# A change to a kernel

A Trainium2 kernel in raw Bass. Each change is traced through the code before it is run; then its result is given, and at the end why.

## The inputs

From the reference program:

~~~python
kernel_name = 'mk_xattn_ffn_d1_seqx_r8_a7a450'
~~~

The reference program's inputs, by name, type and shape:

~~~text
x: float32 [16, 128, 256]
ctx_1024: float32 [16, 128, 128]
L0_xattn_Wq: float32 [256, 2048]
L0_xattn_Wk: float32 [128, 2048]
L0_xattn_Wv: float32 [128, 2048]
L0_xattn_Wo: float32 [2048, 256]
L0_xattn_gq: float32 [128]
L0_xattn_gk: float32 [128]
L0_ffn_w_gate: float32 [1024, 256]
L0_ffn_w_up: float32 [1024, 256]
L0_ffn_w_down: float32 [256, 1024]
L0_ffn_ln_weight: float32 [1024]
~~~

## The kernel

This version passes the check below. Parts that the changes do not touch are left out, as marked.

~~~python
from contextlib import ExitStack
import concourse.bass as bass
from concourse import mybir
from concourse.alu_op_type import AluOpType as ALU
F32 = mybir.dt.float32
F16 = mybir.dt.float16
ACT = mybir.ActivationFunctionType
AX_X = mybir.AxisListType.X
P = 128
B, SQ, DM = 16, 128, 256
SKV, CD = 128, 128
H, D = 16, 128
INNER = H * D
FF = 1024
KT = DM // P
G, HG = 4, 4
GW = HG * D
NT = B * G
FJ = FF // P
ATT_EPS = 1e-5
LN_EPS = 1e-5
Q_EPS = 1e-5
RMS_EPS = 1e-6
TINY = 1e-15
ROUND = 12582912.0
TOP = 4096.0
H_SCALE = 256.0
Q_SHIFT = 2.0 ** -13
SQ_SHIFT = 2.0 ** -21
K_SCALE = 256.0
P_SCALE = 32768.0
O_SHIFT = 2.0 ** -12
AT_SSQ, AT_S, AT_X, AT_O, AT_E = 1, 3, 4, 6, 7
AT_T, AT_GU, AT_HT, AT_DN = 1, 2, 5, 6
FFN_AT = NT + AT_O - AT_GU
F_CHUNKS = 12
FW = 3 * KT * FF // F_CHUNKS
PREP_AT = NT
LN_FIRST = (PREP_AT - AT_E - 1) // G
XB = 4
W_CHUNKS = 6
A_AT = {1: (0, 4), 2: (4, 8)}
LN_AT = {"start": (0, 2), 0: (2, 4), 3: (4, 6), 4: (6, 7), 5: (7, 8)}
LN_BANK = (0, 1, 2, 3, 0, 1, 2, 0)
SLOTS = 4
def build_program(nc, x, ctx, ctxT, wq, wk, wvT, wo, gq, gk, wgT, wuT, wdT, lnw, out):
    stack = ExitStack()
    with stack:
        def sb(name, shape, dt=F32):
            return stack.enter_context(nc.sbuf_tensor(name, shape, dt))
        def pb(name, shape, dt=F32):
            return stack.enter_context(nc.psum_tensor(name, shape, dt))
        def sem(name):
            return stack.enter_context(nc.semaphore(name))
# ... lines 55 to 62 left out
        wq_f = stage[:, 0:KT * INNER].rearrange("p (k n) -> p k n", k=KT)
        wk_f = stage[:, KT * INNER:6144]
        raw = sb("raw", [P, 4096])
        cT_f = raw[:, 0:B * SKV]
        c_f = raw[:, B * SKV:4096].rearrange("p (b n) -> p b n", b=B)
        work = sb("work", [P, 8 * GW])
        wvo = sb("wvo", [P, 6144])
        A_f = wvo[:, H * CD:6144].rearrange("p (h n) -> p h n", h=H)
        wvT_f = wvo[:, 0:H * CD].rearrange("p (h c) -> p h c", h=H)
        wo_f = wvo[:, H * CD:6144].rearrange("p (h n) -> p h n", h=H)
        ident = sb("ident", [P, P], F16)
        ones = sb("ones", [P, 2], F16)
# ... lines 75 to 78 left out
        mv = sb("mv", [P, B, 2])
        rstd = sb("rstd", [P, B])
        negh = sb("negh", [P, 16])
        amax = sb("amax", [P, 4])
# ... lines 83 to 102 left out
        qhl = sb("qhl", [P, 4, 2, GW], F16)
        qsq = work[:, 2 * GW:4 * GW].rearrange("p (s n) -> p s n", s=2)
        qshl = sb("qshl", [P, 2, 2, GW], F16)
        smax = sb("smax", [P, 2, HG])
        nbias = sb("nbias", [P, 2, HG])
        pe = work[:, 4 * GW:6 * GW].rearrange("p (s n) -> p s n", s=2)
        psm = sb("psm", [P, 2, HG])
        rinv = sb("rinv", [P, 2, HG])
        pss = sb("pss", [P, 2, HG])
        phl = sb("phl", [P, 2, 2, GW], F16)
        pT = sb("pT", [P, 2, 2, GW], F16)
        hf = work[:, 0:XB * DM].rearrange("p (s n) -> p s n", s=XB)
        hf_late = wvo[:, 0:2 * XB * DM].rearrange("p (s n) -> p s n", s=2 * XB)
        def hf_of(b):
            return hf[:, b % XB, :] if b < 2 * XB else hf_late[:, b - 2 * XB, :]
        ohl = sb("ohl", [P, 2, 2, GW], F16)
        KQ = pb("KQ", [P, 2 * GW])
        SO = pb("SO", [P, 2 * GW])
        QB = KQ[:, GW:2 * GW]
        SB, OB = SO[:, 0:GW], SO[:, GW:2 * GW]
        TK = pb("TK", [P, 2 * GW], F16)
        EB = pb("EB", [P, 512])
        TM = pb("TM", [P, 2 * GW])
        TPf, MB = TM[:, 0:GW], TM[:, GW:2 * GW]
        TKf = TK[:, :].bitcast(F32)
        KB = (KQ[:, 0:GW], TKf)
# ... lines 129 to 131 left out
        wq_in = [sem(f"wq_in{i}") for i in range(KT)]
        wk_in = sem("wk_in")
        cT_in = sem("cT_in")
        c_in = sem("c_in")
        wvo_in = sem("wvo_in")
# ... lines 137 to 181 left out
        nb_ok = sem("nb_ok")
        exp_ok = sem("exp_ok")
        rinv_ok = sem("rinv_ok")
        pss_ok = sem("pss_ok")
        phi_ok = sem("phi_ok")
        plo_ok = sem("plo_ok")
        pT_in = [sem(f"pT_in{i}") for i in range(2)]
        o_ps = sem("o_ps")
        ohi_ok = sem("ohi_ok")
        olo_ok = sem("olo_ok")
        e_ps = sem("e_ps")
        x1_ok = sem("x1_ok")
        absum = sb("absum", [P, 3])
        wmean = sb("wmean", [P, 3])
        winv = sb("winv", [P, F_CHUNKS])
        roundc = sb("roundc", [P, 1])
        nroundc = sb("nroundc", [P, 1])
        tern = raw[:, 0:3072].bitcast(F16)
        wgq = tern[:, 0:2048].rearrange("p (k n) -> p k n", k=KT)
        wuq = tern[:, 2048:4096].rearrange("p (k n) -> p k n", k=KT)
        wdq = tern[:, 4096:6144].rearrange("p (j n) -> p j n", j=FJ)
        lnr = raw[:, 3072:4096]
        fbuf = wqs[:, :, :, :].rearrange("p a k n -> p (a k n)").bitcast(F32)
        fx, fxr, fo = (fbuf[:, i * 2 * DM:(i + 1) * 2 * DM].rearrange("p (s n) -> p s n", s=2)
                       for i in range(3))
        fxT = fbuf[:, 7 * DM:8 * DM].bitcast(F16).rearrange("p (s k n) -> p s k n", s=2, k=KT)
        fvar = sb("fvar", [P, B])
        fnm = sb("fnm", [P, B])
        xam, xcl, xin, xsc, hss, hva, hrr, ham, hcl, hin, hfa, hcd = (
            sb(n, [P, SLOTS, 1]) for n in ("xam", "xcl", "xin", "xsc", "hss", "hva", "hrr", "ham", "hcl",
                                           "hin", "hfa", "hcd"))
        xcg = sb("xcg", [P, SLOTS, 2])
        def slots(ap, n):
            return ap.rearrange("p (s n) -> p s n", s=n)
        hh = slots(work[:, 0:2 * FF], 2)
        sil = work[:, 2 * FF:3 * FF]
        hqT = work[:, 3 * FF:4 * FF].bitcast(F16).rearrange("p (s j n) -> p s j n", s=2, j=FJ)
        hw = slots(stage[:, 0:2 * FF], 2)
        hr = slots(stage[:, 2 * FF:4 * FF], 2)
        hjunk = slots(stage[:, 5 * FF:6 * FF].bitcast(F16), 2)
        wsum_ok = sem("wsum_ok")
        wgs_ok = sem("wgs_ok")
        wscl_ok = sem("wscl_ok")
        wr_ok = sem("wr_ok")
        wcl_ok = sem("wcl_ok")
        wc_ok = sem("wc_ok")
        lnr_in = sem("lnr_in")
        f_st = sem("f_st")
        f_va = sem("f_va")
        f_rs = sem("f_rs")
        f_nm = sem("f_nm")
        f_fx = sem("f_fx")
        f_xm = sem("f_xm")
        f_xc = sem("f_xc")
        f_xi = sem("f_xi")
        f_sx = sem("f_sx")
        f_xr = sem("f_xr")
        f_xT_ps = sem("f_xT_ps")
        f_xT = sem("f_xT")
        f_gu = sem("f_gu")
        f_sil = sem("f_sil")
        f_hh = sem("f_hh")
        f_sq = sem("f_sq")
        f_va2 = sem("f_va2")
        f_hw = sem("f_hw")
        f_rr = sem("f_rr")
        f_hm = sem("f_hm")
        f_hc = sem("f_hc")
        f_hi = sem("f_hi")
        f_s2 = sem("f_s2")
        f_hr = sem("f_hr")
        f_hT_ps = sem("f_hT_ps")
        f_hT = sem("f_hT")
        f_y = sem("f_y")
        f_out = sem("f_out")
        stored = [sem(f"stored{i}") for i in range(2)]
        block = stack.enter_context(nc.Block())
        def straight(step, lo, hi):
            for s in range(lo, hi):
                step(s // G, s % G)
        def steps(eng, step, ffn):
            straight(step, 0, 2 * G)
            with eng.Fori(2, 2 + F_CHUNKS) as b:
                for g in range(G):
                    step(b, g)
            straight(step, G * (2 + F_CHUNKS), FFN_AT)
            for s in range(G):
                step((FFN_AT + s) // G, (FFN_AT + s) % G)
                ffn(0, s)
            straight(ffn, G, 2 * G)
            with eng.Fori(2, B // G) as b:
                for g in range(G):
                    ffn(b, g)
            straight(ffn, B, B + AT_DN)
        def live(b, g, off, n=NT):
            return not isinstance(b, int) or 0 <= G * b + g - off < n
        def now(b, g):
            return G * b + g if isinstance(b, int) else -1
        def batch(b, g, off):
            return b + (g - off) // G
        def need(eng, s, b, g, off, back=0):
            k = g - off + 1 - back
            if isinstance(b, int):
                if G * b + k > 0:
                    eng.wait_ge(s, G * b + k)
            else:
                eng.wait_ge(s, b * G + k)
        def need_dma(eng, s, b, g, off, back=0):
            k = g - off - back
            if isinstance(b, int):
                if G * b + k >= 0:
                    eng.wait_ge(s, 16 * ((G * b + k) // 2 + 1))
            else:
                eng.wait_ge(s, b * (8 * G) + 16 * (k // 2 + 1))
        def pairs(matmul, out, left, right, start, stop):
            for n, (i, j) in enumerate(((0, 0), (0, 1), (1, 0))):
                last = matmul(out, lhsT=left(i), rhs=right(j), start=start and n == 0, stop=stop and n == 2)
            return last
        def heads(ap):
            return ap.rearrange("p (h n) -> p h n", h=HG)
        def spread(ap, n):
            return ap.rearrange("p (h a) -> p h a", a=1).to_broadcast([P, HG, n])
        def part(n, c):
            return lambda i: (wks[:, i, c] if n == "k" else wqs[:, i, :, c])
        def group_cols(g):
            return slice(g * GW, (g + 1) * GW)
        splits = [(lambda i: cTs[:, i, 0:512], cT_f[:, 0:512], 1)]
        for g in range(G):
            splits.append((part("k", group_cols(g)), wk_f[:, group_cols(g)], 2))
            splits.append((part("q", group_cols(g)), wq_f[:, :, group_cols(g)], 0))
        def c_cols(g):
            return lambda i: cTs[:, i, group_cols(g)]
        for g in range(1, G):
            splits.append((c_cols(g), cT_f[:, group_cols(g)], 1))
        SPLIT_AT = {"start": (0, 5), 0: (5, 7), 1: (7, 9), 4: (9, 10), 5: (10, 11), 6: (11, 12)}
        W_SPLIT, CT_SPLIT = 9, 12
        ln_parts = (slice(0, LN_FIRST), slice(LN_FIRST, B))
        @block.sync
        def _(sp):
            def x_load(i):
                c = slice(XB * i, XB * i + XB)
                sp.dma_start(xs[:, c, :], x[c].rearrange("b p n -> p b n")).then_inc(x_in[i], 16)
            x_load(0)
            sp.dma_start(wk_f, wk).then_inc(wk_in, 16)
            sp.dma_start(wq_f[:, 1, :], wq[P:2 * P]).then_inc(wq_in[1], 16)
            x_load(1)
            sp.dma_start(wo_f, wo.rearrange("(h d) n -> d h n", d=D)).then_inc(wvo_in, 16)
            sp.dma_start(c_f, ctx.rearrange("b p n -> p b n")).then_inc(c_in, 16)
            x_load(2)
            x_load(3)
            for t in range(NT + 4):
                if t == 3:
                    sp.wait_ge(w_lo, W_SPLIT)
                    for c, n, w in ((0, KT, wgT), (2048, KT, wuT), (4096, FJ, wdT)):
                        sp.dma_start(stage[:, c:c + 2048].rearrange("p (k n) -> p k n", k=n),
                                     w.rearrange("(k p) n -> p k n", p=P)).then_inc(ffn_in, 16)
                if t == 12:
                    sp.wait_ge(w_lo, CT_SPLIT)
                    sp.wait_ge(c_lo, B // XB)
                    sp.dma_start(lnr, lnw.to_broadcast([P, FF])).then_inc(lnr_in, 16)
                if t >= 4:
                    k = t - 4
                    sp.wait_ge(plo_ok, k + 1)
                    if k >= 2:
                        sp.wait_ge(o_ps, k - 1)
                    sp.dma_start_transpose(pT[:, k % 2, :, :].rearrange("p a (h n) -> p (a h) n", h=HG),
                                           phl[:, k % 2, :, :].rearrange("p a n -> p (a n)")).then_inc(pT_in[k % 2], 16)
                if 1 <= t <= NT:
                    k = t - 1
                    sp.wait_ge(klo_ok, k + 1)
                    if k >= 2:
                        sp.wait_ge(s_ps, k - 1)
                    sp.dma_start_transpose(kT[:, k % 2, :, :].rearrange("p a (h n) -> p (a h) n", h=HG),
                                           khl[:, k % 2, :, :].rearrange("p a n -> p (a n)")).then_inc(kT_in[k % 2], 16)
            for t in range(B):
                sp.wait_ge(f_out, t + 1)
                sp.dma_start(out[t], fo[:, t % 2, :]).then_inc(stored[t % 2], 16)
            for i in range(2):
                sp.wait_ge(stored[i], 16 * B // 2)
        @block.gpsimd
        def _(pool):
            pool.memset(ident[:, :], 0.0).then_inc(pchain, 1)
            pool.memset(ident_f[:, :], 0.0).then_inc(pchain, 1)
            pool.memset(negh[:, :], -0.5).then_inc(consts, 1)
            pool.memset(ones[:, :], 1.0).then_inc(consts, 1)
            pool.memset(ones_f[:, :], 1.0).then_inc(consts, 1)
            pool.memset(roundc[:, :], ROUND).then_inc(consts, 1)
            pool.memset(nroundc[:, :], -ROUND).then_inc(consts, 1)
            pool.memset(kqe[:, :, :], 1.0).then_inc(consts, 1)
            pool.wait_ge(pchain, 2)
            for eye in (ident, ident_f):
                pool.affine_select(out=eye[:, :], in_=eye[:, :], compare_op=ALU.not_equal, fill=1.0,
                                   base=0, pattern=[[-1, P]], channel_multiplier=1).then_inc(consts, 1)
            pool.wait_ge(consts, 8)
            def roots(lo, hi):
                pool.wait_ge(stats, hi)
                c = slice(XB * lo, XB * hi)
                pool.tensor_tensor(rstd[:, c], rstd[:, c], negh[:, c], ALU.pow).then_inc(rstd_ok, 1)
            roots(0, 1)
            roots(1, 2)
            def c_low(i):
                c = slice(XB * i, XB * i + XB)
                pool.wait_ge(c_hi, i + 1)
                pool.tensor_tensor(cs[:, 1, c, :], c_f[:, c, :], cs[:, 0, c, :], ALU.subtract).then_inc(c_lo, 1)
            def ffn_roots(i):
                c = ln_parts[i]
                pool.wait_ge(f_va, i + 1)
                pool.tensor_tensor(fvar[:, c], fvar[:, c], negh[:, c], ALU.pow).then_inc(f_rs, 1)
            def step(b, g):
                if live(b, g, AT_X):
                    s = (g - AT_X) % 2
                    need(pool, rinv_ok, b, g, AT_X)
                    need_dma(pool, pT_in[s], b, g, AT_X, 2)
                    pool.tensor_tensor(heads(phl[:, s, 0, :]), heads(pe[:, s, :]), spread(rinv[:, s, :], SKV),
                                       ALU.mult).then_inc(phi_ok, 1)
                if live(b, g, 0):
                    s = g % 2
                    need(pool, qsq_ok, b, g, 0)
                    need(pool, ssq_ps, b, g, 0, 2)
                    pool.tensor_tensor(qshl[:, s, 1, :], qsq[:, s, :], qshl[:, s, 0, :],
                                       ALU.subtract).then_inc(qslo_ok, 1)
                if live(b, g, 0, NT + 1):
                    if live(b, g, 0):
                        need(pool, kse_ok, b, g, 0)
                    need(pool, qse_ok, b, g, 1)
                    need(pool, klo_ok, b, g, 0, 4)
                    need(pool, exp_ok, b, g, 0, 5)
                    pool.tensor_tensor(rkq[:, g % 4, :], kqe[:, g % 2, :], negh[:, 0:2 * HG],
                                       ALU.pow).then_inc(root_ok, 1)
                if now(b, g) in range(1, 1 + B // XB):
                    c_low(g - 1 if b == 0 else 3)
                if now(b, g) == 2:
                    roots(2, B // XB)
                if now(b, g) == PREP_AT:
                    ffn_roots(0)
            def ffn(b, g):
                if now(b, g) == 3:
                    pool.wait_ge(lnr_in, 16)
                    pool.wait_ge(wc_ok, F_CHUNKS)
                if now(b, g) == G:
                    ffn_roots(1)
                if live(b, g, 3, B):
                    s, r = (g - 3) % 2, (g - 3) % SLOTS
                    need(pool, f_hh, b, g, 3)
                    need(pool, f_hr, b, g, 3, 2)
                    pool.tensor_tensor(hw[:, s, :], hh[:, s, :], lnr, ALU.mult).then_inc(f_hw, 1)
                    need(pool, f_va2, b, g, 3)
                    need(pool, f_s2, b, g, 3, 4)
                    pool.tensor_tensor(hrr[:, r, :], hva[:, r, :], negh[:, 0:1],
                                       ALU.pow).then_inc(f_rr, 1)
            steps(pool, step, ffn)
        @block.scalar
        def _(act):
            act.dma_start(cT_f, ctxT).then_inc(cT_in, 16)
            act.dma_start(gqk[:, 0:1], gq).then_inc(g_in, 16)
            act.dma_start(gqk[:, 1:2], gk).then_inc(g_in, 16)
            act.dma_start(wq_f[:, 0, :], wq[0:P]).then_inc(wq_in[0], 16)
            act.dma_start(wvT_f, wvT.rearrange("(h d) c -> d h c", d=D)).then_inc(wvo_in, 16)
            def copy_scaled(o, i, s):
                return act.activation(o, i, ACT.Copy, scale=s)
            def ln_high(at):
                for i in range(*LN_AT.get(at, (0, 0))):
                    act.wait_ge(hT_ps, i + 1)
                    act.copy(hT[:, 0, :, 2 * i * SQ:(2 * i + 2) * SQ],
                             LN_banks[LN_BANK[i]].rearrange("p (k n) -> p k n", k=KT)).then_inc(hhi_ok, 1)
            ln_high("start")
            act.wait_ge(scales_ok, 1)
            def split(at):
                for dst, src, n in splits[slice(*SPLIT_AT.get(at, (0, 0)))]:
                    copy_scaled(dst(0), src, scl[:, n:n + 1]).then_inc(w_hi, 1)
            split("start")
            def c_high(i):
                c = slice(XB * i, XB * i + XB)
                act.wait_ge(c_in, 16)
                copy_scaled(cs[:, 0, c, :], c_f[:, c, :], scl[:, 1:2])
                copy_scaled(c_f[:, c, :], c_f[:, c, :], scl[:, 1:2]).then_inc(c_hi, 1)
            def A_out(at):
                for i in range(*A_AT.get(at, (0, 0))):
                    act.wait_ge(A_ps, i + 1)
                    act.copy(A_f[:, 2 * i:2 * i + 2, :],
                             A_banks[i % 4].rearrange("p (h n) -> p h n", h=2)).then_inc(A_cp, 1)
            def step(b, g):
                ln_high(now(b, g) - 1 if now(b, g) > 0 else None)
                if live(b, g, AT_X):
                    s = (g - AT_X) % 2
                    need(act, nb_ok, b, g, AT_X)
                    need(act, plo_ok, b, g, AT_X, 2)
                    for h in range(HG):
                        c = slice(h * SKV, (h + 1) * SKV)
                        ins = act.activation(pe[:, s, c], SB[:, c], ACT.Exp,
                                             scale=rkq[:, (g - AT_X + 1) % 4, HG + h:HG + h + 1],
                                             bias=nbias[:, s, h:h + 1], accum_out=psm[:, s, h:h + 1])
                    ins.then_inc(exp_ok, 1)
                if live(b, g, 0):
                    s = g % 2
                    need(act, q_ps, b, g, 0)
                    need(act, ssq_ps, b, g, 0, 2)
                    act.activation(qshl[:, s, 0, :], QB, ACT.Square, scale=SQ_SHIFT)
                    need(act, qslo_ok, b, g, 0, 2)
                    act.activation(qsq[:, s, :], QB, ACT.Square, scale=SQ_SHIFT).then_inc(qsq_ok, 1)
                    need(act, s_ps, b, g, 0, 4)
                    copy_scaled(qhl[:, g, 0, :], QB, gcol[:, 0:1]).then_inc(qhi_ok, 1)
                split(now(b, g))
                if not isinstance(b, int) and g == 0:
                    c = bass.ds((b - 2) * FW, FW)
                    act.wait_ge(wscl_ok, 1)
                    act.activation(stage[:, c], stage[:, c], ACT.Identity,
                                   scale=winv[:, bass.ds(b - 2, 1)], bias=roundc[:, 0:1]).then_inc(wr_ok, 1)
                if live(b, g, AT_O):
                    s = (g - AT_O) % 2
                    need(act, o_ps, b, g, AT_O)
                    need(act, e_ps, b, g, AT_O, 2)
                    act.activation(ohl[:, s, 0, :], OB, ACT.Copy, scale=O_SHIFT).then_inc(ohi_ok, 1)
                if live(b, g, 0):
                    s = g % 2
                    need(act, k_ps, b, g, 0)
                    need(act, kse_ok, b, g, 0, 2)
                    need(act, ksq_ok, b, g, 0, 1)
                    for h in range(HG):
                        c = slice(h * D, (h + 1) * D)
                        ins = act.activation(kjunk[:, c], KB[s][:, c], ACT.Square, accum_out=kss[:, s, h:h + 1])
                    ins.then_inc(ksq_ok, 1)
                A_out(now(b, g))
                if now(b, g) in range(B // XB):
                    c_high(g)
                if now(b, g) in range(3, 7):
                    act.wait_ge(Ascl_ok, 1)
                    hg = slice((4 * b + g - 3) * HG, (4 * b + g - 2) * HG)
                    copy_scaled(As[:, 0, hg, :], A_f[:, hg, :], sclA[:, 0:1]).then_inc(A_hi, 1)
            def ffn(b, g):
                if now(b, g) == 0:
                    act.wait_ge(f_nm, 1)
                    act.wait_ge(q_ps, NT)
                if now(b, g) == 2 * G - 1:
                    act.wait_ge(f_nm, 2)
                if live(b, g, 0, B):
                    s, t = g % 2, b * G + g
                    need(act, f_xr, b, g, 0, 2)
                    act.activation(fx[:, s, :], xs[:, t, :], ACT.Identity, scale=fvar[:, bass.ds(t, 1)],
                                   bias=fnm[:, bass.ds(t, 1)]).then_inc(f_fx, 1)
                if live(b, g, 3, B):
                    s, r = (g - 3) % 2, (g - 3) % SLOTS
                    need(act, f_hh, b, g, 3)
                    need(act, f_va2, b, g, 3, 4)
                    act.activation(hjunk[:, s, :], hh[:, s, :], ACT.Square,
                                   accum_out=hss[:, r, :]).then_inc(f_sq, 1)
                if live(b, g, AT_GU, B):
                    r = (g - AT_GU) % SLOTS
                    need(act, f_gu, b, g, AT_GU)
                    need(act, f_hh, b, g, AT_GU, 1)
                    act.activation(sil, KQ[:, :], ACT.Silu, scale=xcg[:, r, 0:1]).then_inc(f_sil, 1)
                if live(b, g, AT_T, B):
                    s = (g - AT_T) % 2
                    need(act, f_xT_ps, b, g, AT_T)
                    need(act, f_gu, b, g, AT_T, 2)
                    act.activation(fxT[:, s, :, :], TKf[:, 0:2 * P].rearrange("p (k n) -> p k n", k=KT),
                                   ACT.Identity, bias=nroundc[:, 0:1]).then_inc(f_xT, 1)
                if live(b, g, 0, B):
                    s, r = g % 2, g % SLOTS
                    need(act, f_sx, b, g, 0)
                    need(act, f_xT_ps, b, g, 0, 2)
                    act.activation(fxr[:, s, :], fx[:, s, :], ACT.Identity, scale=xsc[:, r, :],
                                   bias=roundc[:, 0:1]).then_inc(f_xr, 1)
                if live(b, g, AT_HT, B):
                    s = (g - AT_HT) % 2
                    need(act, f_hT_ps, b, g, AT_HT)
                    need(act, f_y, b, g, AT_HT, 2)
                    act.activation(hqT[:, s, :, :], TM[:, :].rearrange("p (j n) -> p j n", j=FJ), ACT.Identity,
                                   bias=nroundc[:, 0:1]).then_inc(f_hT, 1)
            steps(act, step, ffn)
        @block.vector
        def _(dve):
            count = [0]
            def link(ins):
                count[0] += 1
                ins.then_inc(chain, 1)
                dve.wait_ge(chain, count[0])
            def statistics(i):
                c = slice(XB * i, XB * i + XB)
                dve.wait_ge(x_in[i], 16)
                for b in range(c.start, c.stop):
                    ins = dve.bn_stats(st6[:, b, :], xs[:, b, :])
                link(ins)
                for b in range(c.start, c.stop):
                    ins = dve.bn_aggr(mv[:, b, :], st6[:, b, :])
                link(ins)
                dve.tensor_scalar(rstd[:, c], mv[:, c, 1], LN_EPS, H_SCALE ** -2, ALU.add,
                                  ALU.mult).then_inc(stats, 1)
            def layernorm(lo, hi):
                for b in range(lo, hi):
                    dve.wait_ge(rstd_ok, min(b // XB, 2) + 1)
                    if b in (XB, XB + 2):
                        dve.wait_ge(hT_ps, (b - XB) // 2 + 1)
                    if b == 2 * XB:
                        dve.wait_ge(A_ps, H // 2)
                    dve.tensor_scalar(hf_of(b), xs[:, b, :], mv[:, b, 0:1], rstd[:, b:b + 1],
                                      ALU.subtract, ALU.mult).then_inc(h_ok, 1)
            def amax_of(n, src):
                return dve.tensor_reduce(amax[:, n:n + 1], src, axis=AX_X, op=ALU.max, apply_absolute_value=True)
            statistics(0)
            dve.wait_ge(cT_in, 16)
            amax_of(1, cT_f)
            layernorm(0, XB)
            dve.wait_ge(wk_in, 16)
            amax_of(2, wk_f)
            dve.wait_ge(g_in, 32)
            link(dve.tensor_tensor(gg[:, :], gqk[:, 0:1], gqk[:, 1:2], ALU.mult))
# ... lines 589 to 595 left out
            def ln_low(at):
                for i in range(*LN_AT.get(at, (0, 0))):
                    dve.wait_ge(hhi_ok, i + 1)
                    c = slice(2 * i * SQ, (2 * i + 2) * SQ)
                    dve.tensor_tensor(hT[:, 1, :, c], LN_banks[LN_BANK[i]].rearrange("p (k n) -> p k n", k=KT),
                                      hT[:, 0, :, c], ALU.subtract).then_inc(hlo_ok, 1)
            ln_low("start")
            dve.wait_ge(gT_ps, 1)
            link(dve.tensor_reduce(gmax[0:4, :], MB[0:4, P:2 * P], axis=AX_X, op=ALU.max))
            dve.tensor_scalar(gdiag[0:4, :], ident_f[0:4, 0:4], gmax[0:4, 0:1], None, ALU.mult).then_inc(gdiag_ok, 1)
            dve.wait_ge(gmax_ps, 1)
            link(dve.tensor_scalar(tmp[:, 0:4], MB[:, 4:8], TINY, None, ALU.max))
            link(dve.reciprocal(tmp[:, 4:8], tmp[:, 0:4]))
            link(dve.tensor_scalar(scl[:, :], tmp[:, 4:8], TOP, None, ALU.mult))
            link(dve.tensor_scalar(epsk[:, :], scl[:, 1:2], scl[:, 2:3], None, ALU.mult))
            dve.tensor_scalar(epsq[:, :], scl[:, 0:1], scl[:, 0:1], Q_EPS * 2.0 ** -19, ALU.mult, ALU.mult)
            dve.tensor_scalar(mulq[:, :], tmp[:, 7:8], tmp[:, 7:8], 2.0 ** 32, ALU.mult, ALU.mult)
            link(dve.tensor_scalar(epsk[:, :], epsk[:, :], epsk[:, :], D * Q_EPS, ALU.mult, ALU.mult))
            dve.tensor_scalar(gcol[:, :], gg[:, :], tmp[:, 7:8], Q_SHIFT, ALU.mult, ALU.mult).then_inc(scales_ok, 1)
            def split(at):
                lo, hi = SPLIT_AT.get(at, (0, 0))
                for i in range(lo, hi):
                    dst, src, n = splits[i]
                    dve.wait_ge(w_hi, i + 1)
                    dve.scalar_tensor_tensor(out=dst(1), in0=src, scalar=scl[:, n:n + 1], in1=dst(0),
                                             op0=ALU.mult, op1=ALU.subtract).then_inc(w_lo, 1)
            split("start")
            statistics(1)
            def A_max(n):
                dve.wait_ge(A_cp, 4 * n + 4)
                ins = dve.tensor_reduce(amaxA[:, n:n + 1], wvo[:, H * CD + 2048 * n:H * CD + 2048 * n + 2048],
                                        axis=AX_X, op=ALU.max, apply_absolute_value=True)
                if n == 1:
                    link(ins)
                    dve.tensor_reduce(amaxA[:, 2:3], amaxA[:, 0:2], axis=AX_X, op=ALU.max).then_inc(Amax_ok, 1)
            def variances(c):
                dve.wait_ge(f_st, c.stop)
                for t in range(c.start, c.stop):
                    ins = dve.bn_aggr(mv[:, t, :], st6[:, t, :])
                link(ins)
                dve.tensor_scalar(fvar[:, c], mv[:, c, 1], LN_EPS, None, ALU.add).then_inc(f_va, 1)
            def step(b, g):
                if now(b, g) == 0:
                    layernorm(XB, 2 * XB)
                if live(b, g, AT_X):
                    s = (g - AT_X) % 2
                    need(dve, exp_ok, b, g, AT_X)
                    need(dve, phi_ok, b, g, AT_X, 2)
                    dve.tensor_scalar(pss[:, s, :], psm[:, s, :], 1.0 / P_SCALE, None, ALU.mult).then_inc(pss_ok, 1)
                if live(b, g, AT_SSQ):
                    need(dve, ssq_ps, b, g, AT_SSQ)
# ... lines 647 to 649 left out
                if live(b, g, AT_X):
                    s = (g - AT_X) % 2
                    need(dve, pss_ok, b, g, AT_X)
                    dve.reciprocal(rinv[:, s, :], pss[:, s, :]).then_inc(rinv_ok, 1)
                ln_low(now(b, g) - 1 if now(b, g) > 0 else None)
                if now(b, g) in (1, 2):
                    statistics(now(b, g) + 1)
# ... lines 657 to 688 left out
                if not isinstance(b, int) and g == 3:
                    c = bass.ds((b - 2) * FW, FW)
                    dve.wait_ge(wcl_ok, b - 1)
                    dve.tensor_scalar(tern[:, c], stage[:, c], 1.0, None, ALU.min).then_inc(wc_ok, 1)
                split(now(b, g))
                if live(b, g, AT_O):
# ... lines 695 to 737 left out
                if now(b, g) == 3:
# ... lines 739 to 741 left out
                    dve.wait_ge(AgM_ps, 1)
                    link(dve.tensor_scalar(gmaxA[:, 1:2], MB[:, 4:5], TINY, None, ALU.max))
                    link(dve.reciprocal(sclA[:, :], gmaxA[:, 1:2]))
                    link(dve.tensor_scalar(sclA[:, :], sclA[:, :], TOP, None, ALU.mult))
                    link(dve.tensor_scalar(osc[:, :], scl[:, 1:2], sclA[:, :], P_SCALE * O_SHIFT,
                                           ALU.mult, ALU.mult))
# ... lines 748 to 762 left out
            def center(i):
                c = ln_parts[i]
                dve.wait_ge(f_rs, i + 1)
                dve.scalar_tensor_tensor(out=fnm[:, c], in0=mv[:, c, 0], scalar=-1.0, in1=fvar[:, c],
                                         op0=ALU.mult, op1=ALU.mult).then_inc(f_nm, 1)
            def ffn(b, g):
# ... lines 769 to 801 left out
                if live(b, g, 0, B):
                    r = g % SLOTS
                    need(dve, f_xm, b, g, 0)
                    dve.tensor_scalar(xcl[:, r, :], xam[:, r, :], 1e-5, None, ALU.max).then_inc(f_xc, 1)
                if live(b, g, 3, B):
                    r = (g - 3) % SLOTS
# ... lines 808 to 822 left out
                if live(b, g, 0, B):
# ... lines 824 to 826 left out
                    dve.tensor_scalar(xcg[:, r, :], wmean[:, 0:2], xcl[:, r, :], 1.0 / 127, ALU.mult, ALU.mult)
                    dve.tensor_scalar(xsc[:, r, :], xin[:, r, :], 127.0, None, ALU.mult).then_inc(f_sx, 1)
                if live(b, g, AT_DN, B):
                    s, r, t = (g - AT_DN) % 2, (g - AT_DN) % SLOTS, b * G + g - AT_DN
# ... lines 831 to 843 left out
        def _(te):
            def wvo_product(i):
                for j in range(2):
                    ins = te.matmul(A_banks[i % 4][:, j * DM:(j + 1) * DM], lhsT=wvT_f[:, 2 * i + j, :],
                                    rhs=wo_f[:, 2 * i + j, :], start=True, stop=True)
                ins.then_inc(A_ps, 1)
            te.wait_ge(consts, 8)
            def ln_transposes(at):
                for i in range(*LN_AT.get(at, (0, 0))):
                    te.wait_ge(h_ok, 2 * i + 2)
                    bank = LN_banks[LN_BANK[i]]
                    if i == 7:
                        te.wait_ge(hlo_ok, 5)
                    for k in range(KT):
                        for j in range(2):
                            c = (2 * k + j) * P
                            ins = te.transpose(bank[:, c:c + P], hf_of(2 * i + j)[:, k * P:(k + 1) * P], ident_f[:, :])
                    ins.then_inc(hT_ps, 1)
# ... lines 862 to 868 left out
            def step(b, g):
# ... lines 870 to 946 left out
                if now(b, g) == 3:
# ... lines 948 to 953 left out
                    te.wait_ge(A_cp, H // 2)
                ln_transposes(now(b, g) if now(b, g) >= 0 else None)
                if now(b, g) == 2 * G - 1:
                    te.wait_ge(wsum_ok, 3)
# ... lines 958 to 1005 left out
_OUT = (B, SQ, DM)
def kernel(x, ctx_1024, L0_xattn_Wq, L0_xattn_Wk, L0_xattn_Wv, L0_xattn_Wo, L0_xattn_gq, L0_xattn_gk,
# ... lines 1008 to 1029 left out
    args = [nc.dram_tensor(k, v.shape, mybir.dt.from_np(v.dtype), kind="ExternalInput").ap()
            for k, v in arrays.items()]
    args.append(nc.dram_tensor("out_0", _OUT, F32, kind="ExternalOutput").ap())
# ... lines 1033 to 1036 left out
~~~

## The check

Each version is built for the chip and then run in the instruction-level simulator with its race detector on. The run must end, and the outputs must be finite and agree with the reference within bounds. A version can fail by a data race, a semaphore race, a deadlock, NaN or inf, wrong values, a read of memory that it has not written, or a refusal by the build. The simulator fills memory that was never written with NaN and refuses most reads of bytes that still belong to an earlier tile. The race detector takes semaphore waits and drains, with what follows from them, as order. Queue order serves between TensorE's matmuls and transposes, except in the row-tile case below; on another engine it does not order a compute instruction's write after an earlier compute instruction's read, whatever the distance. It also counts as data races, when nothing orders them, two engines on one PSUM bank and 32-partition quadrant, reads included; two matmuls from different row tiles of one tiling mode into one bank and quadrant; and two Pool instructions in which different Q7 cores both read or both write the same 16 partitions, the cores being counted from each operand's start partition. A wait on an engine's compute instruction covers its earlier compute instructions. Most reads of SBUF or PSUM bytes last written under another tensor's name are refused, padding included.

## Change 1, to the kernel above

~~~diff
--- before.py
+++ after.py
@@ -379,6 +379,8 @@
                 pool.tensor_tensor(rstd[:, c], rstd[:, c], negh[:, c], ALU.pow).then_inc(rstd_ok, 1)
             roots(0, 1)
             roots(1, 2)
+            pool.wait_ge(wk_in, 16)
+            pool.tensor_scalar(wvo[:, 0:512], wk_f[:, 0:512], rstd[:, 0:1], None, ALU.mult)
             def c_low(i):
                 c = slice(XB * i, XB * i + XB)
                 pool.wait_ge(c_hi, i + 1)
~~~

### Trace

1. There is one hunk, on the Pool queue between `roots(1, 2)` and `def c_low`. It adds `pool.wait_ge(wk_in, 16)` and a `tensor_scalar` that reads `wk_f[:, 0:512]` and `rstd[:, 0:1]` and writes `wvo[:, 0:512]`. No increment is attached. No PSUM is touched and no space is added.

2. Legality and shapes. `wk_f = stage[:, KT * INNER:6144]` is stage columns 4096 to 6143, so the source is [128, 512] fp32. The output is [128, 512] fp32 in a [128, 6144] tensor. The scalar is a [128, 1] fp32 operand. All of it is in SBUF, which Pool may access. Nothing here gives the build a reason to refuse.

3. Is the source written? `sp.dma_start(wk_f, wk).then_inc(wk_in, 16)` is the only printed increment of `wk_in`, and 16 is its full count. The Trainium skill's DMA page says that the full 16 means all data landed. The new wait closes this read. It also cannot hang, since the load stands second on the SP queue with no wait before it.

4. Is `rstd[:, 0:1]` ready? `roots(0, 1)` writes columns 0 to 3 on Pool, then `roots(1, 2)` waits `stats` 2 and writes columns 4 to 7. The new read is on the same engine and on the same partitions, so each Q7 core reads what it wrote itself. `stats` is counted by DVE and does not name the Pool write. DVE's `layernorm(0, XB)` does wait `rstd_ok` 1 and precedes `statistics(1)` on its queue, whose increment takes `stats` to 2. So the wait for 2 follows completion of `roots(0, 1)`. This closes.

5. Who owns the destination? `wvT_f = wvo[:, 0:H * CD]` is columns 0 to 2047, with 128 per head. Columns 0 to 511 are heads 0 to 3. They are written by `act.dma_start(wvT_f, ...).then_inc(wvo_in, 16)`, fifth on the Activation queue, and read by TensorE in `wvo_product`, `lhsT=wvT_f[:, 2 * i + j, :]`, for i = 0 (heads 0, 1) and i = 1 (heads 2, 3).

6. Is the Pool write ordered after that load? The waits ahead of it are `consts` 8, `stats` 1, `stats` 2 and `wk_in` 16. None is `wvo_in`. `wk_in` belongs to a DMA on another issuing queue, and the DMA page says that nothing orders DMAs across the 16 engines. `stats` 2 comes from DVE after `x_in`, `cT_in`, `wk_in`, `g_in`, `gT_ps`, `gmax_ps` and `w_hi` waits. None of those printed names is the wvT load. A link could only arrive through a TensorE wait among omitted lines (589 to 595, 862 to 868), which cannot be judged.

7. Suppose the load were known complete. Is the Pool write then ordered against the products? Before the load lands, the DMA and Pool both write columns 0 to 511. After it lands, products 0 and 1 read those columns. The Activation engine drains `A_ps` 1 to 4 in `A_out` at step 1, because `A_AT = {1: (0, 4), 2: (4, 8)}`. Pool reaches the new write before any `step`, and it never waits for `A_ps` or `A_cp` there. If the write comes before the products, they read wk data times rstd in place of Wv, and A for heads 0 to 3 would be wrong. If it comes during them, it is an unordered write against a read. The call sites of `wvo_product` are left out.

8. Later users. `hf_late` covers `wvo[:, 0:2048]`, and batch 8 writes columns 0 to 255. That waits `rstd_ok` 3, from `roots(2, B // XB)`, behind the new instruction on the Pool queue, as well as `A_ps` 8. A wait on an engine's compute instruction covers its earlier compute instructions, so this overlap closes. The protection sits after the products' reads and does nothing for steps 6 and 7.

9. The source's reuse. SP refills stage columns 4096 onward at t = 3 after `w_lo` 9, having waited for `klo_ok` 2 at t = 2. The producer of `klo_ok` is in omitted lines, so whether this covers the Pool read is left open. The verdict does not need it.

10. Ranking. First comes the unordered pair on `wvo[:, 0:512]`: the Activation-queue DMA write against the Pool write, with TensorE's reads of the same bytes next. No printed wait orders either. Wrong values in the product A would follow on schedules where Pool lands between load and product, but the race detector meets the unordered access first. The forecast is a data race.

Verdict before the run: it fails with a data race (chance of passing: 3 in 100).

### Result

The version failed with a data race.

~~~text
RaceCondition: Single-core race (core 0)
WRITE(wvo) without proper synchronization with prior op WRITE(wvo) that updates wvo_in to 32, but this WRITE only waited on wvo_in >= 0. The prior op is SDMA packets on HWDGE queue of Activation (qActDynamicHW) engines 0,1,2,3,4,5,6,7,8,9,10,11,12,13,14,15 (#4 on engine 0).
Prior Instruction I-857 : ACT DMACopy out=[dt.float32@wvo_set:[[6144, 128], [128, 16], [1, 128]]] in=[dt.float32@in_wvT_set:[[512, 32], [16384, 16], [1, 512]]] queue=qActDynamicHW mode=Copy oob_is_err=True cce_op=AluOpType.bypass single_packet=False dst_dge_shape=(262144, 4, 512, 16, 1048576, 32, 0, 1) ant_dge_precooked=False  update:S[wvo_in]+=16
Current Instruction I-504 :  PL TensorScalarPtr wait:S[wk_in]>=16 out=[dt.float32@wvo_set:[[6144, 128], [1, 512]]] in=[dt.float32@stage_set+4096:[[6144, 128], [1, 512]], dt.float32@rstd_set:[[16, 128], [1, 1]]] op0=AluOpType.mult reverse0=False op1=AluOpType.bypass reverse1=False apply_transpose=False is_tensor_scalar_addr=False is_scalar_tensor_tensor=False is_tensor_tensor_scan=False negate_second_output=False 
~~~

## Trying a fix

Steps 5 and 6 found this fault. The prior write is the Activation-queue wvT load, `I-857`, the one that takes `wvo_in` to 32; the current write is the added Pool `tensor_scalar`, `I-504`, which waited on `wvo_in` >= 0. A repair must give the product bytes free at that moment. Waiting for products 0 and 1 before the steps might deadlock, so slot 0 of `phl` serves: 1024 fp16, or 512 fp32.

~~~diff
--- before.py
+++ after.py
@@ -381,5 +381,6 @@
             roots(1, 2)
             pool.wait_ge(wk_in, 16)
-            pool.tensor_scalar(wvo[:, 0:512], wk_f[:, 0:512], rstd[:, 0:1], None, ALU.mult)
+            pool.tensor_scalar(phl[:, 0, :, :].rearrange("p a n -> p (a n)").bitcast(F32), wk_f[:, 0:512],
+                               rstd[:, 0:1], None, ALU.mult)
             def c_low(i):
                 c = slice(XB * i, XB * i + XB)
~~~

No load or product touches `phl`. Its printed uses start at step 4, where Pool waits `rinv_ok`; that follows Activation's `exp_ok`, behind its step 2 wait for `qslo_ok` 1, which covers the new instruction. The stage refill waits `w_lo` 9, likely behind `ssq_ps` 1 and so `qslo_ok` 1. The size matches and no space is added. The remaining risks are an omitted alias of `phl`, that refill order and the bitcast view. Chance of passing: 90 in 100.

The patched version passed the check.

The run confirms that no checked fault remains with the product in `phl`; the version was not run on a chip. The patch cures the fault: Pool leaves the bytes of the wvT load alone, and no wait is added. It gives up only `wvo` as destination; no printed line reads the product there. The "must" of the try is too strict: a write to `wvo` ordered after the load and after the reads of products 0 and 1 would be free of this race too. Whether a wait for those products would deadlock was never tested. The link from `ssq_ps` to `qslo_ok` in the `stage` refill order and the absence of an alias of `phl` were guesses at left-out lines.

## Why change 1 failed

The deciding rule is the DMA page's: a DMA's data has landed only at its full completion count; here `wk_in`, which belongs to a DMA on another issuing queue, says nothing of the wvT load. Two loads raise `wvo_in`, wvT and `wo_f`, so its full count is 32. Before the change no printed Pool instruction wrote `wvo`. A chip could be harmed too: bytes landing between load and product would give `wvo_product` scaled wk. Not run.

The trace in hindsight. The forecast of a data race was right, and step 6 decided it. The result settles that step's open doubt: the checker found no link through omitted lines. Step 6 is inexact in three places, none of which changes its verdict: its list of Pool waits leaves out `pchain` 2, which Pool's own memsets raise; its list of DVE waits leaves out `rstd_ok`, `hhi_ok` and `chain`; and it looks for a TensorE wait in lines 589 to 595, which belong to the DVE block. Step 5 holds on a recount: heads 0 to 3 are 4 × 128 = 512 columns. Step 7's second fault, against TensorE's reads, rests on left-out `wvo_product` calls and the first run does not reach it; the patched version lacks it, since Pool no longer writes `wvo`. Step 9's doubt about the reuse of `stage` concerns a read that the patched version keeps, and it passed the check.

To carry over. When an added instruction writes into a shared buffer, list every DMA that fills the same bytes under any view name, and look for a wait on that DMA's own full count, on the writing engine or on another engine whose later increment it waits for; then do the same for the buffer's readers. A wait that guards the source does not by itself protect the destination.
